# A change to a kernel

A Trainium2 kernel in Tile for eight cores. Each change is traced through the code before it is run; then its result is given, and at the end why.

## The inputs

From the reference program:

~~~python
kernel_name = 'mk_sandwich_d2_jaxref_r8_e1bb50'
~~~

The reference program's inputs, by name, type and shape, before any split over the cores:

~~~text
L0_attn_data: bfloat16 [2, 1024, 128]
L0_attn_W_qkv: bfloat16 [128, 3072]
L0_attn_b_qkv: bfloat16 [3072]
L0_attn_W_out: bfloat16 [1024, 128]
L0_attn_b_out: bfloat16 [128]
L0_ffn_enc_W: bfloat16 [128, 256]
L0_ffn_enc_b: bfloat16 [256]
L0_ffn_s2c_W: bfloat16 [256, 64]
L0_ffn_s2c_b: bfloat16 [64]
L0_ffn_rW1: bfloat16 [64, 64]
L0_ffn_rb1: bfloat16 [64]
L0_ffn_rW2: bfloat16 [64, 8]
L0_ffn_rb2: bfloat16 [8]
L0_ffn_We1: bfloat16 [8, 64, 128]
L0_ffn_be1: bfloat16 [8, 128]
L0_ffn_We2: bfloat16 [8, 128, 64]
L0_ffn_be2: bfloat16 [8, 64]
L0_ffn_c2s_W: bfloat16 [64, 256]
L0_ffn_c2s_b: bfloat16 [256]
L0_ffn_dec_W: bfloat16 [256, 128]
L0_ffn_dec_b: bfloat16 [128]
L0_ffn_ln_g: bfloat16 [128]
L0_ffn_ln_b: bfloat16 [128]
L1_attn_w_qkv: bfloat16 [384, 128]
L1_attn_b_qkv: bfloat16 [384]
L1_attn_w_o: bfloat16 [128, 128]
L1_attn_b_o: bfloat16 [128]
L1_ffn_Wr: bfloat16 [128, 8]
L1_ffn_W1: bfloat16 [8, 128, 512]
L1_ffn_b1: bfloat16 [8, 512]
L1_ffn_W2: bfloat16 [8, 512, 128]
L1_ffn_b2: bfloat16 [8, 128]
~~~

## The kernel

This version passes the check below.

~~~python
import numpy as np
import ml_dtypes
import concourse.bass as bass
import concourse.tile as tile
from concourse import mybir
F32 = mybir.dt.float32
BF = mybir.dt.bfloat16
HF = mybir.dt.float16
I32 = mybir.dt.int32
U32 = mybir.dt.uint32
AF = mybir.ActivationFunctionType
ALU = mybir.AluOpType
AX = mybir.AxisListType
PSUM = bass.MemoryType.PSUM
def input_shard_spec():
    return {"L0_attn_data": ("core_a", None, None)}
SAFE = 60.0
def kernel(tc, ins, outs):
    nc = tc.nc
    out = outs[0]
    x = ins["L0_attn_data"]
    eye = np.eye(128, dtype=np.float32)
    hm = (np.arange(128)[:, None] % 8 == np.arange(128)[None, :] % 8).astype(np.float32)
    c_ident = nc.inline_tensor(eye.astype(np.float16), name="own_ident")
    blk = (np.arange(128)[:, None] // 32 == np.arange(4)[None, :]).astype(np.float32)
    c_misc = nc.inline_tensor(np.concatenate([eye, hm, blk], axis=1).astype(ml_dtypes.bfloat16), name="own_misc")
    with (
        tc.tile_pool(name="wp", bufs=1) as wp,
        tc.tile_pool(name="wk", bufs=2) as wk,
        tc.tile_pool(name="sm", bufs=4) as sm,
    ):
        def row1(ap):
            return ap.rearrange("(a n) -> a n", a=1)
        xk = wp.tile([128, 8, 128], BF, name="xk")
        xs = x[0].rearrange("(p b) d -> p b d", p=128)
        for hh, eng in ((0, nc.sync), (1, nc.scalar)):
            eng.dma_start(out=xk[:, hh * 4:hh * 4 + 4, :], in_=xs[:, hh * 4:hh * 4 + 4, :])
        pid = nc.partition_id()
        grp = pid // 4
        qi = pid % 4
        wqkv = wp.tile([128, 3, 256], BF, name="wqkv")
        nc.sync.dma_start(
            out=wqkv[:],
            in_=ins["L0_attn_W_qkv"][:, :].rearrange("d (s c) -> d s c", s=3)[:, :, bass.ds(qi * 256, 256)],
        )
        ident = wp.tile([128, 128], HF, name="ident")
        nc.sync.dma_start(out=ident[:], in_=c_ident[:, :])
        bq = ins["L0_attn_b_qkv"]
        bcolb = wp.tile([128, 2], BF, name="bcolb")
        nc.sync.dma_start(out=bcolb[:], in_=bq[0:1024].rearrange("(n w) -> w n", w=128)[:, bass.ds(qi * 2, 2)])
        bvb = wp.tile([128, 4, 64], BF, name="bvb")
        nc.sync.dma_start(
            out=bvb[:].rearrange("p h d -> p (h d)"), in_=row1(bq[2048:3072])[:, bass.ds(qi * 256, 256)].to_broadcast([128, 256]),
        )
        dum = wp.tile([1, 4], F32, name="dum")
        ones = wp.tile([1, 256], BF, name="ones")
        nc.gpsimd.memset(ones[:], 1.0)
        wrm = wp.tile([128, 512], HF, name="wrm")
        nc.gpsimd.memset(wrm[:], 0.0)
        vA = wp.tile([128, 8, 4, 65], HF, name="vA")
        nc.gpsimd.memset(vA[:, :, :, 64:65], 1.0)
        nc.scalar.activation(dum[0:1, 0:1], ones[0:1, 0:1], AF.Exp)
        mhalf = wp.tile([128, 4], F32, name="mhalf")
        nc.gpsimd.memset(mhalf[:], -0.5)
        wout = wp.tile([128, 2, 128], BF, name="wout")
        wo_all = ins["L0_attn_W_out"][:, :].rearrange("(j p) d -> p j d", p=128)
        nc.sync.dma_start(out=wout[:], in_=wo_all[:, bass.ds(qi * 2, 2), :])
        misc = wp.tile([128, 260], BF, name="misc")
        nc.sync.dma_start(out=misc[:], in_=c_misc[:, :])
        identb = misc[:, 0:128]
        hmask = misc[:, 128:256]
        blk32 = misc[:, 256:260]
        xo = wp.tile([128, 2, 128], BF, name="xo")
        nc.sync.dma_start(
            out=xo[:],
            in_=x[0].rearrange("(p q b) d -> p q b d", p=128, q=4)[:, bass.ds(qi, 1), :, :],
        )
        rows = wp.tile([1, 2048], BF, name="rows")
        ro = {}
        o = 0
        def addrow(key, ap, n):
            nonlocal o
            ro[key] = (o, n)
            nc.sync.dma_start(out=rows[0:1, o:o + n], in_=ap)
            o += n
        def R(key, i=0, w=None):
            a, n = ro[key]
            w = n if w is None else w
            return rows[0:1, a + i * w:a + i * w + w]
        addrow("b_out", row1(ins["L0_attn_b_out"][:]), 128)
        addrow("enc_b", row1(ins["L0_ffn_enc_b"][:]), 256)
        addrow("s2c_b", row1(ins["L0_ffn_s2c_b"][:]), 64)
        addrow("be2", ins["L0_ffn_be2"][:, :].rearrange("(a e) m -> a (e m)", a=1), 512)
        addrow("c2s_b", row1(ins["L0_ffn_c2s_b"][:]), 256)
        addrow("dec_b", row1(ins["L0_ffn_dec_b"][:]), 128)
        addrow("b1qkv", row1(ins["L1_attn_b_qkv"][:]), 384)
        addrow("b_o", row1(ins["L1_attn_b_o"][:]), 128)
        b2 = wp.tile([128, 128], BF, name="b2")
        g32 = wp.tile([128, 2, 32], HF, name="g32")
        encw = wp.tile([128, 256], BF, name="encw")
        s2cw = wp.tile([128, 2, 64], BF, name="s2cw")
        rw1 = wp.tile([128, 64], BF, name="rw1")
        rw2 = wp.tile([65, 8], BF, name="rw2")
        we1 = wp.tile([128, 8, 128], BF, name="we1")
        we2 = wp.tile([128, 8, 64], BF, name="we2")
        c2sw = wp.tile([128, 256], BF, name="c2sw")
        decw = wp.tile([128, 2, 128], BF, name="decw")
        lng = wp.tile([128, 2, 128], BF, name="lng")
        wqkv1 = wp.tile([128, 3, 128], BF, name="wqkv1")
        wo1 = wp.tile([128, 128], BF, name="wo1")
        wr = wp.tile([128, 8], BF, name="wr")
        w1 = wp.tile([128, 8, 512], HF, name="w1")
        w1a = wp.tile([128, 8, 512], BF, name="w1a")
        w1b = wp.tile([128, 8, 512], BF, name="w1b")
        w2 = wp.tile([128, 8, 4, 128], BF, name="w2")
        send = wp.tile([128, 8, 258], HF, name="send")
        recv = wp.tile([128, 8, 258], HF, name="recv")
        wall = wp.tile([128, 3072], BF, name="wall")
        woall = wp.tile([64, 16, 128], BF, name="woall")
        ball = wp.tile([1, 3072], BF, name="ball")
        def late_loads():
            q = nc.sync
            for t in (rw1, we1):
                nc.gpsimd.memset(t[64:128], 0.0)
            q.dma_start(out=wall[:], in_=ins["L0_attn_W_qkv"][:, :])
            q.dma_start(out=woall[:], in_=ins["L0_attn_W_out"][:, :].rearrange("(h p) d -> p h d", p=64))
            q.dma_start(out=ball[:], in_=row1(bq[:]))
            q.dma_start(out=encw[:], in_=ins["L0_ffn_enc_W"][:, :])
            q.dma_start(out=s2cw[:], in_=ins["L0_ffn_s2c_W"][:, :].rearrange("(j p) d -> p j d", p=128))
            q.dma_start(out=rw1[0:64, :], in_=ins["L0_ffn_rW1"][:, :])
            q.dma_start(out=rw1[64:65, :], in_=row1(ins["L0_ffn_rb1"][:]))
            q.dma_start(out=rw2[0:64, :], in_=ins["L0_ffn_rW2"][:, :])
            q.dma_start(out=rw2[64:65, :], in_=row1(ins["L0_ffn_rb2"][:]))
            q.dma_start(out=we1[0:64, :, :], in_=ins["L0_ffn_We1"][:, :, :].rearrange("e m h -> m e h"))
            q.dma_start(out=we1[64:65, :, :].rearrange("a e h -> a (e h)"), in_=ins["L0_ffn_be1"][:, :].rearrange("(a e) h -> a (e h)", a=1))
            q.dma_start(out=we2[:], in_=ins["L0_ffn_We2"][:, :, :].rearrange("e h m -> h e m"))
            for a in range(2):
                q.dma_start(out=c2sw[a * 64:(a + 1) * 64, :], in_=ins["L0_ffn_c2s_W"][:, :])
            q.dma_start(out=decw[:], in_=ins["L0_ffn_dec_W"][:, :].rearrange("(j p) d -> p j d", p=128))
            for i, k in enumerate(("L0_ffn_ln_g", "L0_ffn_ln_b")):
                q.dma_start(out=lng[:, i, :], in_=row1(ins[k][:]).to_broadcast([128, 128]))
            q.dma_start(out=wqkv1[:], in_=ins["L1_attn_w_qkv"][:, :].rearrange("(j p) d -> p j d", p=128))
            q.dma_start(out=wo1[:], in_=ins["L1_attn_w_o"][:, :])
            q.dma_start(out=wr[:], in_=ins["L1_ffn_Wr"][:, :])
            W1 = ins["L1_ffn_W1"]
            q.dma_start(out=w1a[1:128, :, :], in_=W1[:, 1:128, :].rearrange("e d h -> d e h"))
            q.dma_start(out=w1a[0:1, :, :].rearrange("a e h -> a (e h)"), in_=ins["L1_ffn_b1"][:, :].rearrange("(a e) h -> a (e h)", a=1))
            nc.gpsimd.memset(ct[64:128, :], 0.0)
            nc.gpsimd.memset(ct[64:65, :], 1.0)
            nc.gpsimd.memset(rt[64:65, :], 1.0)
            nc.gpsimd.memset(g32[:], 0.0)
            nc.gpsimd.memset(b2[:], 0.0)
            for k in range(4):
                q.dma_start(out=b2[k * 32:k * 32 + 8, :], in_=ins["L1_ffn_b2"][:, :])
            nc.gpsimd.memset(w1b[0:1, :, :], 0.0)
            q.dma_start(out=w1b[1:128, :, :], in_=W1[:, 0:1, :].rearrange("e a h -> a e h").to_broadcast([127, 8, 512]))
            for e in range(8):
                nc.gpsimd.tensor_tensor(w1[:, e, :], w1a[:, e, :], w1b[:, e, :], ALU.subtract)
            q.dma_start(out=w2[:], in_=ins["L1_ffn_W2"][:, :, :].rearrange("e (n p) d -> p e n d", p=128))
        ct = wp.tile([128, 256], HF, name="ct")
        rt = wp.tile([65, 256], HF, name="rt")
        iota = wp.tile([128, 8], U32, name="iota")
        nc.gpsimd.iota(iota[:], [[1, 8]], base=0, channel_multiplier=0)
        def moments(src, n, tag):
            st = sm.tile([128, n, 6], F32, name="st_" + tag)
            mv = sm.tile([128, n, 2], F32, name="mv_" + tag)
            for b in range(n):
                nc.vector.bn_stats(st[:, b, :], src(b))
            for b in range(n):
                nc.vector.bn_aggr(mv[:, b, :], st[:, b, :])
            return mv
        def rsqrt(var, n, tag):
            rs = sm.tile([128, n], F32, name="rs_" + tag)
            v = sm.tile([128, n], F32, name="v_" + tag)
            nc.vector.tensor_scalar(v[:], var, 1e-5, None, ALU.add)
            nc.gpsimd.tensor_tensor(rs[:], v[:], mhalf[:, 0:n], ALU.pow)
            return rs
        def stats(src, n, tag):
            mv = moments(src, n, tag)
            return mv, rsqrt(mv[:, :, 1], n, tag)
        def norm(dst, src, mv, rs, b):
            nc.vector.tensor_scalar(dst, src, mv[:, b, 0:1], rs[:, b:b + 1], ALU.subtract, ALU.mult)
        ET = mybir.EngineType
        order = tc.manual_schedule(engines={ET.PE, ET.Activation, ET.DVE, ET.Pool})
        order.__enter__()
        pool_y = tc.tile_pool(name="psY", bufs=1, space=PSUM)
        psY = pool_y.__enter__()
        with (
            tc.tile_pool(name="psS", bufs=2, space=PSUM) as psS,
            tc.tile_pool(name="psO", bufs=1, space=PSUM) as psO,
            tc.tile_pool(name="psP", bufs=2, space=PSUM) as psP,
            tc.tile_pool(name="pp", bufs=3) as pp,
        ):
            def keep_warm(n):
                t = psP.tile([128, 512], F32, name="warm0", tag="p")
                for i in range(n):
                    nc.tensor.matmul(t[:], wrm[:, 0:128], wrm[:])
            xnT = wp.tile([128, 1024], HF, name="xnT")
            keep_warm(9)
            st01 = [stats(lambda b: xk[:, g * 4 + b, :], 4, "a%d" % g) for g in range(2)]
            bcol = wp.tile([128, 2], F32, name="bcol")
            nc.gpsimd.tensor_copy(bcol[:], bcolb[:])
            nc.gpsimd.memset(send[:], 0.0)
            qT = wp.tile([128, 4, 2, 256], HF, name="qT")
            kT = wp.tile([128, 2, 1024], HF, name="kT")
            def proj_k(j, g, eng):
                k_ps = psP.tile([128, 512], F32, name="k_ps", tag="p")
                nc.tensor.matmul(k_ps[:], wqkv[:, 1, j * 128:(j + 1) * 128], xnT[:, g * 512:(g + 1) * 512])
                if eng == 0:
                    nc.scalar.copy(kT[:, j, g * 512:(g + 1) * 512], k_ps[:])
                else:
                    nc.vector.tensor_copy(kT[:, j, g * 512:(g + 1) * 512], k_ps[:])
            xns, tps = [], []
            for g in range(2):
                mv, rs = st01[g]
                xn = wp.tile([128, 4, 128], HF, name="xn%d" % g)
                nmr = sm.tile([128, 1], F32, name="nmr%d" % g)
                nc.vector.scalar_tensor_tensor(nmr[:], mv[:, 3, 0:1], -1.0, rs[:, 3:4], ALU.mult, ALU.mult)
                for b in range(3):
                    norm(xn[:, b, :], xk[:, g * 4 + b, :], mv, rs, b)
                nc.scalar.activation(xn[:, 3, :], xk[:, g * 4 + 3, :], AF.Identity, bias=nmr[:], scale=rs[:, 3:4])
                tp = psP.tile([128, 512], HF, name="tp", tag="p")
                for b in (0, 1, 3, 2):
                    if g == 1 and b == 3:
                        proj_k(0, 0, 0)
                    nc.tensor.transpose(tp[:, b * 128:(b + 1) * 128], xn[:, b, :], ident[:])
                if g == 0:
                    keep_warm(4)
                    nc.scalar.copy(xnT[:, 0:512], tp[:])
                else:
                    nc.vector.tensor_copy(xnT[:, 512:1024], tp[:])
            def chunk(c):
                return (qi + (1 + c)) % 4 if c < 3 else qi
            def proj_q(c, j):
                q_ps = psP.tile([128, 256], F32, name="q_ps", tag="p")
                nc.tensor.matmul(q_ps[:], wqkv[:, 0, j * 128:(j + 1) * 128], xnT[:, bass.ds(chunk(c) * 256, 256)])
                nc.vector.tensor_scalar(qT[:, c, j, :], q_ps[:], bcol[:, j:j + 1], None, ALU.add)
            def proj_v(k2):
                ps, tag = ((psY, "yps"), (psO, "ops"), (psP, "p"), (psP, "p"))[k2]
                v_ps = ps.tile([128, 2, 4, 64], F32, name="v_ps", tag=tag)
                for k in range(2):
                    kb = k2 * 2 + k
                    nc.tensor.matmul(v_ps[:, k, :, :], xnT[:, kb * 128:(kb + 1) * 128], wqkv[:, 2, :])
                nc.vector.tensor_tensor(
                    vA[:, k2 * 2:k2 * 2 + 2, :, 0:64], v_ps[:], bvb[:].unsqueeze(1).to_broadcast([128, 2, 4, 64]), ALU.add,
                )
            S, P, O, Y, ON, OT = {}, {}, {}, {}, {}, {}
            def emit_S(g, dummies=0):
                u, cc = divmod(g, 4)
                c, j = divmod(u, 2)
                t = S[g] = psS.tile([128, 2, 2, 256], F32, name="S")
                for i in range(dummies):
                    nc.tensor.matmul(t[:, 0, :, :].rearrange("p k q -> p (k q)"), wrm[:, 0:128], wrm[:])
                for k in range(2):
                    kb = cc * 2 + k
                    for h in range(2):
                        nc.tensor.matmul(
                            t[:, h, k, :],
                            kT[h * 64:(h + 1) * 64, j, kb * 128:(kb + 1) * 128],
                            qT[h * 64:(h + 1) * 64, c, j, :],
                        )
            def emit_exp(g):
                u, cc = divmod(g, 4)
                if cc == 0:
                    P[u] = pp.tile([128, 2, 8, 256], BF, name="P")
                nc.scalar.activation(P[u][:, :, cc * 2:cc * 2 + 2, :], S.pop(g)[:], AF.Exp, scale=0.125)
            def emit_AV(g):
                u, cc = divmod(g, 4)
                c, j = divmod(u, 2)
                if cc == 0:
                    O[u] = psO.tile([128, 4, 65], F32, name="ops", tag="ops")
                for k in range(2):
                    kb = cc * 2 + k
                    for h in range(2):
                        for qb in range(2):
                            nc.tensor.matmul(
                                O[u][:, qb * 2 + h, :],
                                P[u][:, h, kb, qb * 128:(qb + 1) * 128],
                                vA[:, kb, j * 2 + h, :],
                                start=(kb == 0 and h == 0 and qb == 0), stop=(kb == 7), skip_group_check=True,
                            )
            def post1(u):
                ops = O.pop(u)
                ri = sm.tile([128, 4], F32, name="ri")
                nc.vector.reciprocal(ri[:], ops[:, :, 64])
                on = ON[u] = wk.tile([128, 4, 64], HF, name="on")
                nc.vector.tensor_tensor(on[:], ops[:, :, 0:64], ri[:].unsqueeze(2).to_broadcast([128, 4, 64]), ALU.mult)
            def post2(u, ps=None, tag="p"):
                on = ON.pop(u)
                tp = (ps or psP).tile([128, 256], HF, name="otp", tag=tag)
                for qb in range(2):
                    nc.tensor.transpose(tp[:, qb * 128:(qb + 1) * 128], on[:, qb * 2:qb * 2 + 2, :].rearrange("p a b -> p (a b)"), ident[:])
                oT = OT[u] = wk.tile([128, 256], HF, name="oT")
                nc.vector.tensor_copy(oT[:], tp[:])
            def post3(u):
                c, j = divmod(u, 2)
                oT = OT.pop(u)
                if j == 0:
                    Y[c] = psY.tile([128, 2, 128], F32, name="yps", tag="yps")
                for qb in range(2):
                    nc.tensor.matmul(
                        Y[c][:, qb, :], oT[:, qb * 128:(qb + 1) * 128], wout[:, j, :],
                        start=(j == 0 and qb == 0), stop=(j == 1), skip_group_check=True,
                    )
                if j == 1 and c < 3:
                    nc.vector.tensor_copy(
                        send[:, bass.ds(grp * 4 + chunk(c), 1), 0:256].rearrange("p a f -> p (a f)"),
                        Y[c][:].rearrange("p a b -> p (a b)"),
                    )
            mq = wp.tile([128, 4, 2], F32, name="mq")
            mm = wp.tile([128, 4], F32, name="mm")
            def bound_q(c):
                nc.vector.tensor_reduce(mq[:, c, :], qT[:, c, :, :], axis=AX.X, op=ALU.max, apply_absolute_value=True)
            mk = wp.tile([128, 2, 2], F32, name="mk")
            def bound_k(j, i):
                nc.vector.tensor_reduce(
                    mk[:, i, j:j + 1], kT[:, j, i * 512:(i + 1) * 512], axis=AX.X, op=ALU.max, apply_absolute_value=True,
                )
            hsel = wp.tile([128, 2], F32, name="hsel")
            nc.gpsimd.memset(hsel[:], 0.0)
            nc.gpsimd.memset(hsel[0:64, 0:1], 1.0)
            nc.gpsimd.memset(hsel[64:128, 1:2], 1.0)
            onec = wp.tile([128, 1], F32, name="onec")
            nc.gpsimd.memset(onec[:], 1.0)
            msq = wp.tile([128, 2, 4], F32, name="msq")
            def bound1():
                nc.vector.tensor_reduce(mm[:, 0:2], mq[:].rearrange("p c j -> p j c"), axis=AX.X, op=ALU.max)
                nc.vector.tensor_tensor(mm[:, 2:4], mk[:, 0, :], mk[:, 1, :], ALU.max)
                for i in range(2):
                    nc.vector.scalar_tensor_tensor(msq[:, i, :], mm[:], hsel[:, i:i + 1], mm[:], ALU.mult, ALU.mult)
            def bound2():
                nrm = psP.tile([1, 2, 4], F32, name="nrm", tag="p")
                nc.tensor.matmul(nrm[:].rearrange("a i c -> a (i c)"), onec[:], msq[:].rearrange("p i c -> p (i c)"))
                qn = sm.tile([1, 2, 2], F32, name="qn")
                nc.vector.tensor_copy(qn[:], nrm[:, :, 0:2])
                prod = sm.tile([1, 2, 2], F32, name="prod")
                nc.vector.tensor_tensor(prod[:], qn[:], nrm[:, :, 2:4], ALU.mult)
                ok = sm.tile([1, 4], F32, name="okf")
                nc.vector.tensor_scalar(ok[:], prod[:].rearrange("a i c -> a (i c)"), (8.0 * SAFE) ** 2, None, ALU.is_le)
                allok = sm.tile([1, 1], F32, name="allok")
                nc.vector.tensor_reduce(allok[:], ok[:], axis=AX.X, op=ALU.min)
                nc.vector.tensor_scalar(
                    send[0:1, :, 256:257].rearrange("a s f -> a (s f)"), allok[:].to_broadcast([1, 8]), -1.0, 1.0, ALU.mult, ALU.add,
                )
            def add_recv():
                yf = Y[3][:].rearrange("p a b -> p (a b)")
                for b in range(2):
                    nc.tensor.matmul(Y[3][:, b, :], ones[0:1, 0:128], R("b_out"), start=False, stop=False, skip_group_check=True)
                for s in range(4):
                    nc.tensor.matmul(
                        yf, ident[:], recv[:, bass.ds(grp * 4 + s, 1), 0:256].rearrange("p a f -> p (a f)"),
                        start=False, stop=False, skip_group_check=True,
                    )
            def exchange():
                with tc.collective(replica_groups=[list(range(8))], shared_outs=[recv[:]], sems=1) as cc:
                    (rsem,) = cc.sems
                    cc.remote_dma_broadcast_einops(recv[:], send[:], remote_sem=rsem, rearrange="R p S f -> S p R f")
                    cc.wait_inc(rsem, 16, acquire=[recv[:]])
            w1T = wp.tile([128, 3, 128], BF, name="w1T")
            woT = wp.tile([128, 128], BF, name="woT")
            wop = wp.tile([128, 128], BF, name="wop")
            def prep_l1():
                tw = psP.tile([128, 3, 128], BF, name="tw", tag="p")
                for s in range(3):
                    nc.tensor.transpose(tw[:, s, :], wqkv1[:, s, :], identb)
                nc.scalar.copy(w1T[:], tw[:])
                nc.gpsimd.tensor_copy(wop[:].rearrange("d (j h) -> d h j", h=8), wo1[:].rearrange("d (h j) -> d h j", h=8))
                two = psP.tile([128, 128], BF, name="two", tag="p")
                nc.tensor.transpose(two[:], wop[:], identb)
                nc.scalar.copy(woT[:], two[:])
            nmx = wp.tile([128, 2], F32, name="nmx")
            vxe = wp.tile([128, 2], F32, name="vxe")
            xo64 = wp.tile([128, 2, 128], F32, name="xo64")
            def stats_xo():
                mvx = moments(lambda b: xo[:, b, :], 2, "xo")
                nc.vector.tensor_scalar(nmx[:], mvx[:, :, 0], -1.0, None, ALU.mult)
                nc.vector.tensor_scalar(vxe[:], mvx[:, :, 1], 1e-5, None, ALU.add)
                nc.vector.tensor_scalar(xo64[:], xo[:], 1.0 / 64, None, ALU.mult)
            fill = {g: [] for g in range(40)}
            proj_q(0, 0)
            proj_k(0, 1, 0)
            proj_v(0)
            proj_v(1)
            emit_S(0)
            emit_S(1)
            proj_q(0, 1)
            proj_k(1, 0, 1)
            fill[0] += [lambda: proj_v(2), late_loads]
            fill[1] += [lambda: proj_v(3)]
            fill[2] += [lambda: proj_k(1, 1, 1)]
            av = {30: 31}
            for a in range(30):
                av[a] = a // 2 * 2 + 2
            for u in range(7):
                fill[4 * u + 4] += [lambda u=u: post1(u)]
                fill[4 * u + 6] += [lambda u=u: post2(u)]
                fill[4 * u + 8 if u < 6 else 31] += [lambda u=u: post3(u)]
            for c, j, st in ((1, 0, 5), (1, 1, 7), (2, 0, 11), (2, 1, 15), (3, 0, 19), (3, 1, 21)):
                fill[st] += [lambda c=c, j=j: proj_q(c, j)]
            for st, j, i in ((11, 0, 0), (13, 0, 1), (14, 1, 0), (15, 1, 1)):
                fill[st] += [lambda j=j, i=i: bound_k(j, i)]
            for st, c in ((17, 0), (19, 1), (21, 2), (23, 3)):
                fill[st] += [lambda c=c: bound_q(c)]
            fill[25] += [bound1]
            fill[26] += [bound2]
            fill[27] += [stats_xo]
            fill[28] += [exchange]
            for g in range(32):
                emit_exp(g)
                first = g < 4
                if first:
                    emit_S(g + 2)
                for f in fill[g] if g < 2 else []:
                    f()
                for a in range(31):
                    if av[a] == g:
                        emit_AV(a)
                for f in fill[g] if g >= 2 else []:
                    f()
                if not first and g < 30:
                    emit_S(g + 2)
            emit_AV(31)
            flag = wp.tile([1, 1], I32, name="flag")
            nc.vector.tensor_reduce(flag[:], recv[0:1, :, 256], axis=AX.X, op=ALU.max)
            post1(7)
            prep_l1()
            add_recv()
            yps = Y[3]
        unsafe = nc.values_load(
            flag[0:1, 0:1], min_val=0, max_val=1, skip_runtime_bounds_check_because="the flag is a maximum over zeros and ones",
        )
        with tc.If(unsafe != 0):
            with (
                tc.tile_pool(name="fbS", bufs=1, space=PSUM) as fbS,
                tc.tile_pool(name="fbP", bufs=2, space=PSUM) as fbP,
                tc.tile_pool(name="fbO", bufs=1, space=PSUM) as fbO,
                tc.tile_pool(name="fbs", bufs=2) as fbs,
                tc.tile_pool(name="fb1", bufs=1) as fb1,
            ):
                nc.vector.memset(ON[7][:], 0.0)
                for b in range(2):
                    nc.tensor.matmul(yps[:, b, :], ones[0:1, 0:128], R("b_out"), start=(b == 0), stop=False, skip_group_check=True)
                with tc.For_i(0, 16) as h:
                    qh = fb1.tile([64, 256], F32, name="qh")
                    kh = fb1.tile([64, 1024], F32, name="kh")
                    vh = fb1.tile([128, 8, 64], BF, name="vh")
                    t = fbP.tile([64, 256], F32, name="fq", tag="f")
                    nc.tensor.matmul(t[:], ball[0:1, bass.ds(h * 64, 64)], ones[0:1, :], start=True, stop=False)
                    nc.tensor.matmul(t[:], wall[:, bass.ds(h * 64, 64)], xnT[:, bass.ds(qi * 256, 256)], start=False, stop=True)
                    nc.vector.tensor_copy(qh[:], t[:])
                    for g in range(2):
                        t = fbP.tile([64, 512], F32, name="fk", tag="f")
                        nc.tensor.matmul(t[:], wall[:, bass.ds(h * 64 + 1024, 64)], xnT[:, g * 512:(g + 1) * 512])
                        nc.vector.tensor_copy(kh[:, g * 512:(g + 1) * 512], t[:])
                    t = fbP.tile([128, 8, 64], F32, name="fv", tag="f")
                    for kb in range(8):
                        nc.tensor.matmul(t[:, kb, :], ones[0:1, 0:128], ball[0:1, bass.ds(h * 64 + 2048, 64)], start=True, stop=False)
                        nc.tensor.matmul(t[:, kb, :], xnT[:, kb * 128:(kb + 1) * 128], wall[:, bass.ds(h * 64 + 2048, 64)], start=False, stop=True)
                    nc.vector.tensor_copy(vh[:], t[:])
                    for b in range(2):
                        sc = fbS.tile([128, 1024], F32, name="fsc")
                        for g in range(2):
                            nc.tensor.matmul(sc[:, g * 512:(g + 1) * 512], qh[:, b * 128:(b + 1) * 128], kh[:, g * 512:(g + 1) * 512])
                        mx = fbs.tile([128, 1], F32, name="fmx")
                        nc.vector.tensor_reduce(mx[:], sc[:], axis=AX.X, op=ALU.max)
                        nm = fbs.tile([128, 1], F32, name="fnm")
                        nc.vector.tensor_scalar(nm[:], mx[:], -0.125, None, ALU.mult)
                        pr = fbs.tile([128, 1024], HF, name="fpr")
                        ssum = fbs.tile([128, 1], F32, name="fsum")
                        nc.scalar.activation(pr[:], sc[:], AF.Exp, bias=nm[:], scale=0.125, accum_out=ssum[:])
                        ri = fbs.tile([128, 1], F32, name="fri")
                        nc.vector.reciprocal(ri[:], ssum[:])
                        pt = fbs.tile([128, 8, 128], HF, name="fpt")
                        for g in range(2):
                            t = fbP.tile([128, 4, 128], HF, name="ftp", tag="f")
                            for kb in range(4):
                                nc.tensor.transpose(t[:, kb, :], pr[:, (g * 4 + kb) * 128:(g * 4 + kb + 1) * 128], ident[:])
                            nc.vector.tensor_copy(pt[:, g * 4:g * 4 + 4, :], t[:])
                        o = fbO.tile([128, 64], F32, name="fo")
                        for kb in range(8):
                            nc.tensor.matmul(o[:], pt[:, kb, :], vh[:, kb, :], start=(kb == 0), stop=(kb == 7))
                        on = fbs.tile([128, 64], HF, name="fon")
                        nc.vector.tensor_scalar(on[:], o[:], ri[:], None, ALU.mult)
                        t = fbP.tile([64, 128], HF, name="fot", tag="f")
                        nc.tensor.transpose(t[:], on[:], ident[:])
                        ot = fbs.tile([64, 128], HF, name="fotS")
                        nc.vector.tensor_copy(ot[:], t[:])
                        nc.tensor.matmul(
                            yps[:, b, :], ot[:], woall[:, bass.ds(h, 1), :].rearrange("p a d -> p (a d)"),
                            start=False, stop=False, skip_group_check=True,
                        )
        if True:
            nc.scalar.activation(dum[0:1, 1:2], ones[0:1, 0:1], AF.Sigmoid)
            n4 = wp.tile([128, 2, 128], HF, name="n4")
            nc.gpsimd.memset(n4[:, :, 0:1], 1.0)
            def warm(t, n, src=None):
                src = wrm if src is None else src
                for i in range(n):
                    nc.tensor.matmul(t, src[:, 0:t.shape[0]], src[:, 0:t.shape[1]])
            def mid(y, base, tag, n=None, during=None):
                X, nm, ve, X64 = base
                mv = moments(lambda b: y[:, b, :], 2, tag)
                def col(name):
                    return sm.tile([128, 2], F32, name=name + "_" + tag)
                v, rs, rv, nmu, cov, vv, ve2, rs2, nm2 = [col(k) for k in ("v", "rs", "rv", "nmu", "cov", "vv", "ve", "rs2", "nm2")]
                nc.vector.tensor_scalar(v[:], mv[:, :, 1], 1e-5, None, ALU.add)
                nc.gpsimd.tensor_tensor(rs[:], v[:], mhalf[:, 0:2], ALU.pow)
                nc.vector.tensor_scalar(nmu[:], mv[:, :, 0], -1.0, None, ALU.mult)
                nc.vector.reciprocal(rv[:], v[:])
                junk = wk.tile([128, 2, 128], BF, name="junk")
                def covar(b):
                    nc.vector.scalar_tensor_tensor(
                        junk[:, b, :], y[:, b, :], mv[:, b, 0:1], X64[:, b, :], ALU.subtract, ALU.mult, accum_out=cov[:, b:b + 1],
                    )
                covar(0)
                nc.vector.tensor_tensor(vv[:], mv[:, :, 1], rv[:], ALU.mult)
                covar(1)
                if during is not None:
                    during(junk[:].rearrange("p b d -> p (b d)"))
                nc.vector.tensor_tensor(vv[:], vv[:], ve[:], ALU.add)
                for b in range(2):
                    nc.vector.scalar_tensor_tensor(ve2[:, b:b + 1], cov[:, b:b + 1], rs[:, b:b + 1], vv[:, b:b + 1], ALU.mult, ALU.add)
                nc.gpsimd.tensor_tensor(rs2[:], ve2[:], mhalf[:, 0:2], ALU.pow)
                for b in range(2):
                    nc.vector.scalar_tensor_tensor(nm2[:, b:b + 1], nmu[:, b:b + 1], rs[:, b:b + 1], nm[:, b:b + 1], ALU.mult, ALU.add)
                xx = wp.tile([128, 2, 128], F32, name="x_" + tag)
                for b in range(2):
                    nc.vector.scalar_tensor_tensor(xx[:, b, :], y[:, b, :], rs[:, b:b + 1], X[:, b, :], ALU.mult, ALU.add)
                last = n is not None
                lo = 1 if last else 0
                if last:
                    x64 = wk.tile([128, 2, 128], F32, name="xc")
                    for b in range(2):
                        nc.scalar.activation(x64[:, b, :], xx[:, b, :], AF.Identity, bias=nm2[:, b:b + 1])
                if n is None:
                    n = wk.tile([128, 2, 128], HF, name="n_" + tag)
                for b in range(2):
                    nc.vector.tensor_scalar(n[:, b, lo:], xx[:, b, lo:], nm2[:, b:b + 1], rs2[:, b:b + 1], ALU.add, ALU.mult)
                if not last:
                    x64 = wk.tile([128, 2, 128], F32, name="x64_" + tag)
                    nc.scalar.activation(x64[:], xx[:], AF.Copy, scale=1.0 / 64)
                return (xx, nm2, ve2, x64), n, rs2
        def transposed(ps, n, tag, fill=None):
            tp = ps.tile([128, 256], HF, name="tp_" + tag, tag="a")
            nT = wk.tile([128, 256], HF, name="nT_" + tag)
            for b in range(2):
                nc.tensor.transpose(tp[:, b * 128:(b + 1) * 128], n[:, b, :], ident[:])
            nc.vector.tensor_copy(nT[:], tp[:])
            if fill is not None:
                warm(fill, 3)
            return nT
        def gates(lg, dt, tag, sigmoid, between=lambda: None):
            mx = sm.tile([128, 2, 8], F32, name="mx_" + tag)
            ix = sm.tile([128, 2, 8], U32, name="ix_" + tag)
            for b in range(2):
                nc.vector.max(mx[:, b, :], lg[:, b, :])
            d = sm.tile([128, 2], F32, name="d_" + tag)
            nc.vector.scalar_tensor_tensor(d[:], mx[:, :, 0], -1.0, mx[:, :, 1], ALU.mult, ALU.subtract)
            for b in range(2):
                nc.vector.max_index(ix[:, b, :], mx[:, b, :], lg[:, b, :])
            if not sigmoid:
                nc.vector.tensor_scalar(d[:], d[:], 0.5, None, ALU.mult)
            t = sm.tile([128, 2, 8], F32, name="t_" + tag)
            between()
            for b in range(2):
                nc.scalar.activation(
                    t[:, b, :], lg[:, b, :], AF.Sigmoid if sigmoid else AF.Tanh, bias=d[:, b:b + 1], scale=2.0 if sigmoid else 1.0,
                )
            e = sm.tile([128, 2, 2, 8], F32, name="e_" + tag)
            nc.vector.tensor_tensor(
                e[:], iota[:].unsqueeze(1).unsqueeze(1).to_broadcast([128, 2, 2, 8]),
                ix[:, :, 0:2].unsqueeze(3).to_broadcast([128, 2, 2, 8]), ALU.is_equal,
            )
            m = sm.tile([128, 2, 8], F32, name="m_" + tag)
            nc.vector.tensor_tensor(m[:], e[:, :, 0, :], e[:, :, 1, :], ALU.add)
            g = sm.tile([128, 2, 8], dt, name="g_" + tag)
            if sigmoid:
                nc.vector.tensor_tensor(g[:], t[:], m[:], ALU.mult)
            else:
                nc.vector.tensor_scalar(m[:], m[:], 0.5, None, ALU.mult)
                nc.vector.scalar_tensor_tensor(g[:], t[:], 1.0, m[:], ALU.add, ALU.mult)
            return g
        on1 = ones[0:1, 0:128]
        with (
            tc.tile_pool(name="psA", bufs=2, space=PSUM) as psA,
            tc.tile_pool(name="psB", bufs=2, space=PSUM) as psB,
            tc.tile_pool(name="psH", bufs=2, space=PSUM) as psH,
            tc.tile_pool(name="psW2", bufs=1, space=PSUM) as psW,
        ):
            wt = psW.tile([128, 256], F32, name="warm_c")
            post2(7, psA, "a")
            warm(wt[:], 4)
            post3(7)
            warm(wt[:], 7)
            enc = [psB.tile([128, 256], F32, name="enc%d" % i, tag="b") for i in range(2)]
            for i in range(2):
                nc.tensor.matmul(enc[i][:], R("enc_b", i, 128), ones[0:1, :], start=True, stop=False)
            sp = [wk.tile([128, 256], HF, name="sp%d" % i) for i in range(2)]
            eos = []
            for hf in range(2):
                eo = psH.tile([128, 2, 4, 64], F32, name="eo", tag="h")
                for b in range(2):
                    nc.tensor.matmul(eo[:, b, :, :], on1, R("be2", hf, 256), start=(b == 0), stop=False, skip_group_check=True)
                eos.append(eo)
            ct_ps = psA.tile([64, 256], F32, name="ct_ps", tag="a")
            nc.tensor.matmul(ct_ps[:], R("s2c_b"), ones[0:1, :], start=True, stop=False)
            b1, n2, _ = mid(yps, (xo, nmx, vxe, xo64), "a", during=lambda t: warm(wt[:], 9, t))
            n2T = transposed(psA, n2, "c", wt[:])
            for i in range(2):
                nc.tensor.matmul(enc[i][:], encw[:, i * 128:(i + 1) * 128], n2T[:], start=False, stop=True)
                nc.scalar.activation(sp[i][:], enc[i][:], AF.Sigmoid)
            warm(wt[:], 3)
            for i in range(2):
                nc.tensor.matmul(ct_ps[:], s2cw[:, i, :], sp[i][:], start=False, stop=(i == 1))
            nc.vector.tensor_copy(ct[0:64, :], ct_ps[:])
            r_ps = psA.tile([64, 256], F32, name="r_ps", tag="a")
            warm(wt[:], 5)
            nc.tensor.matmul(r_ps[:], rw1[:], ct[:])
            nc.scalar.activation(rt[0:64, :], r_ps[:], AF.Tanh)
            hT = wk.tile([128, 8, 256], HF, name="hT")
            hp = []
            def emit_h0(e2):
                ps, tag = (psY, "yps") if e2 == 2 else (psB, "b")
                h_ps = ps.tile([128, 2, 256], F32, name="h_ps", tag=tag)
                for e in range(2):
                    nc.tensor.matmul(h_ps[:, e, :], we1[:, e2 * 2 + e, :], ct[:])
                hp.append(h_ps)
            def relu(e2):
                if e2 == 0:
                    nc.vector.tensor_scalar(hT[:, 0:2, :], hp[0][:], 0.0, None, ALU.max)
                else:
                    nc.scalar.activation(hT[:, e2 * 2:e2 * 2 + 2, :], hp[e2][:], AF.Relu)
            emit_h0(0)
            relu(0)
            emit_h0(1)
            relu(1)
            lg = psA.tile([128, 2, 8], F32, name="lg", tag="a")
            for b in range(2):
                nc.tensor.matmul(lg[:, b, :], rt[:, b * 128:(b + 1) * 128], rw2[:])
            emit_h0(2)
            emit_h0(3)
            g = gates(lg, HF, "m0", True, lambda: relu(2))
            relu(3)
            of_ps = psA.tile([128, 256], F32, name="of_ps", tag="a")
            eg = wk.tile([128, 2, 8, 64], HF, name="eg")
            for hf in range(2):
                if hf == 1:
                    smp = [ps.tile([128, 256], F32, name="sm%d" % i, tag=tag) for i, (ps, tag) in enumerate(((psB, "b"), (psY, "yps")))]
                    for i in range(2):
                        nc.tensor.matmul(smp[i][:], R("c2s_b", i, 128), ones[0:1, :], start=True, stop=False)
                    warm(wt[:], 2)
                for b in range(2):
                    for e in range(4):
                        nc.tensor.matmul(
                            eos[hf][:, b, e, :], hT[:, hf * 4 + e, b * 128:(b + 1) * 128], we2[:, hf * 4 + e, :],
                            start=False, stop=True, skip_group_check=True,
                        )
                for b in range(2):
                    nc.vector.tensor_tensor(
                        eg[:, b, hf * 4:hf * 4 + 4, :], eos[hf][:, b, :, :],
                        g[:, b, hf * 4:hf * 4 + 4].unsqueeze(2).to_broadcast([128, 4, 64]), ALU.mult,
                    )
            warm(wt[:], 4)
            for hf in range(2):
                for b in range(2):
                    for e in range(hf * 4, hf * 4 + 4, 2):
                        nc.tensor.matmul(
                            of_ps[:, b * 128:(b + 1) * 128], eg[:, b, e:e + 2, :].rearrange("p a m -> p (a m)"), ident[:],
                            start=(hf == 0 and b == 0 and e == 0), stop=(e == 6), skip_group_check=True,
                        )
            of = wk.tile([128, 256], HF, name="of")
            nc.vector.tensor_copy(of[:], of_ps[:])
            sp2 = [wk.tile([128, 256], HF, name="sp2%d" % i) for i in range(2)]
            de_ps = psA.tile([128, 2, 128], F32, name="de_ps", tag="a")
            for b in range(2):
                nc.tensor.matmul(de_ps[:, b, :], on1, R("dec_b"), start=(b == 0), stop=False, skip_group_check=True)
            warm(wt[:], 2)
            for i in range(2):
                nc.tensor.matmul(smp[i][:], c2sw[:, i * 128:(i + 1) * 128], of[:], start=False, stop=True)
                nc.scalar.activation(sp2[i][:], smp[i][:], AF.Sigmoid)
            warm(wt[:], 2)
            for i in range(2):
                for b in range(2):
                    nc.tensor.matmul(de_ps[:, b, :], sp2[i][:, b * 128:(b + 1) * 128], decw[:, i, :], start=False, stop=(i == 1), skip_group_check=True)
            kvp = [psB.tile([128, 256], F32, name="kv%d" % b, tag="b") for b in range(2)]
            for b in range(2):
                nc.tensor.matmul(kvp[b][:], on1, R("b1qkv")[:, 128:384], start=True, stop=False)
            q_ps = psH.tile([128, 256], F32, name="q1_ps", tag="h")
            nc.tensor.matmul(q_ps[:], R("b1qkv")[:, 0:128], ones[0:1, :], start=True, stop=False)
            y1_ps = psH.tile([128, 2, 128], F32, name="y1_ps", tag="h")
            for b in range(2):
                nc.tensor.matmul(y1_ps[:, b, :], on1, R("b_o"), start=(b == 0), stop=False, skip_group_check=True)
            warm(wt[:], 24)
            de = wk.tile([128, 2, 128], F32, name="de")
            nc.scalar.activation(de[:], de_ps[:], AF.Sigmoid)
            nc.scalar.activation(dum[0:1, 2:3], de[0:1, 0, 0:1], AF.Gelu)
            mv, rs = stats(lambda b: de[:, b, :], 2, "d")
            w = wk.tile([128, 2, 128], F32, name="w")
            z = wk.tile([128, 2, 128], F32, name="z")
            for b in range(2):
                nc.vector.scalar_tensor_tensor(w[:, b, :], de[:, b, :], mv[:, b, 0:1], lng[:, 0, :], ALU.subtract, ALU.mult)
            for b in range(2):
                nc.vector.scalar_tensor_tensor(z[:, b, :], w[:, b, :], rs[:, b:b + 1], lng[:, 1, :], ALU.mult, ALU.add)
            b2x, n3, _ = mid(z, b1, "b", during=lambda t: warm(wt[:], 13, t))
            n3T = transposed(psA, n3, "f", wt[:])
            kv = [wk.tile([128, 256], HF, name="kvs%d" % b) for b in range(2)]
            for b in range(2):
                nc.tensor.matmul(kvp[b][:], n3T[:, b * 128:(b + 1) * 128], w1T[:, 1:3, :].rearrange("p a b -> p (a b)"), start=False, stop=True)
            nc.scalar.copy(kv[0][:], kvp[0][:])
            nc.vector.tensor_copy(kv[1][:], kvp[1][:])
            nc.tensor.matmul(q_ps[:], w1T[:, 0, :], n3T[:], start=False, stop=True)
            q1 = wk.tile([128, 256], HF, name="q1")
            KV_ps = psA.tile([128, 128], F32, name="KV_ps", tag="a")
            for b in range(2):
                nc.tensor.matmul(KV_ps[:], kv[b][:, 128:256], kv[b][:, 0:128], start=(b == 0), stop=(b == 1))
            KVf = wk.tile([128, 128], HF, name="KVf")
            nc.vector.scalar_tensor_tensor(KVf[:], KV_ps[:], 1.0 / 64, hmask, ALU.mult, ALU.mult)
            nc.scalar.activation(q1[:], q_ps[:], AF.Copy, scale=64.0)
            G_ps = psA.tile([128, 128], F32, name="G_ps", tag="a")
            warm(wt[:], 3)
            nc.tensor.matmul(G_ps[:], KVf[:], woT[:])
            warm(wt[:], 12)
            G = wk.tile([128, 128], HF, name="G")
            nc.vector.tensor_copy(G[:], G_ps[:])
            Ga = wp.tile([128, 8, 128], HF, name="Ga")
            with tc.collective(replica_groups=[list(range(8))], shared_outs=[Ga[:]], sems=1) as cc:
                (gsem,) = cc.sems
                cc.remote_dma_broadcast_einops(Ga[:], G[:], remote_sem=gsem, repeat="R p f -> S p R f")
                cc.wait_inc(gsem, 16, acquire=[Ga[:]])
            for b in range(2):
                for s in range(4):
                    nc.tensor.matmul(
                        y1_ps[:, b, :], q1[:, b * 128:(b + 1) * 128],
                        Ga[:, bass.ds(grp * 4 + s, 1), :].rearrange("p a f -> p (a f)"),
                        start=False, stop=(s == 3), skip_group_check=True,
                    )
            warm(wt[:], 26)
            b3, _, n4rs = mid(y1_ps, b2x, "g", n4)
        pool_y.__exit__(None, None, None)
        with (
            tc.tile_pool(name="psG", bufs=3, space=PSUM) as psG,
            tc.tile_pool(name="gp", bufs=4) as gp,
            tc.tile_pool(name="psE", bufs=2, space=PSUM) as psE,
        ):
            n4l = wk.tile([128, 2, 128], HF, name="n4l")
            n4c = b3[3]
            def low(b):
                nc.vector.scalar_tensor_tensor(n4l[:, b, :], n4c[:, b, :], n4rs[:, b:b + 1], n4[:, b, :], ALU.mult, ALU.subtract)
            low(0)
            n4T = transposed(psE, n4, "h")
            low(1)
            acc = wp.tile([128, 2, 128], F32, name="acc")
            def emit_h(e):
                h = psG.tile([128, 4, 256], F32, name="h1", tag="g")
                for n in range(4):
                    nc.tensor.matmul(h[:, n, :], w1[:, e, n * 128:(n + 1) * 128], n4T[:])
                return h
            def emit_gelu(h):
                ge = gp.tile([128, 4, 256], HF, name="ge")
                nc.scalar.activation(ge[:], h[:], AF.Gelu)
                return ge
            def emit_y(e, ge):
                ye = psE.tile([128, 4 if e == 3 else 2, 128], F32, name="ye", tag="a")
                for b in range(2):
                    for n in range(4):
                        nc.tensor.matmul(ye[:, b, :], ge[:, n, b * 128:(b + 1) * 128], w2[:, e, n, :], start=(n == 0), stop=(n == 3))
                if e == 3:
                    for b in range(2):
                        nc.tensor.matmul(ye[:, 2 + b, :], gD[:, b, :, :].rearrange("p k r -> p (k r)"), b2[:])
                for b in range(2):
                    if e == 0:
                        nc.vector.tensor_scalar(acc[:, b, :], ye[:, b, :], g1[:, b, e:e + 1], None, ALU.mult)
                    else:
                        nc.vector.scalar_tensor_tensor(acc[:, b, :], ye[:, b, :], g1[:, b, e:e + 1], acc[:, b, :], ALU.mult, ALU.add)
                if e == 3:
                    nc.vector.tensor_tensor(acc[:], ye[:, 2:4, :], acc[:], ALU.add)
            ges = {}
            ges[0] = emit_gelu(emit_h(0))
            tpl = psE.tile([128, 256], HF, name="tp_l", tag="a")
            n4lT = wk.tile([128, 256], HF, name="nT_l")
            for b in range(2):
                nc.tensor.transpose(tpl[:, b * 128:(b + 1) * 128], n4l[:, b, :], ident[:])
            nc.vector.tensor_copy(n4lT[:], tpl[:])
            h1 = emit_h(1)
            lg1 = psE.tile([128, 2, 8], F32, name="lg1", tag="a")
            for b in range(2):
                for a, nT in enumerate((n4T, n4lT)):
                    nc.tensor.matmul(lg1[:, b, :], nT[:, b * 128:(b + 1) * 128], wr[:], start=(a == 0), stop=(a == 1))
            ges[1] = emit_gelu(h1)
            g1 = gates(lg1, F32, "m1", False)
            ges[2] = emit_gelu(emit_h(2))
            gT = wk.tile([128, 2, 32], HF, name="gT")
            gD = wk.tile([128, 2, 4, 32], HF, name="gD")
            xf = wk.tile([128, 2, 128], F32, name="xf")
            for e in range(8):
                emit_y(e, ges.pop(e))
                if e < 5:
                    ges[e + 3] = emit_gelu(emit_h(e + 3))
                if e == 1:
                    nc.vector.tensor_copy(g32[:, :, 0:8], g1[:])
                    nc.vector.transpose(gT[:].rearrange("p b c -> p (b c)"), g32[:].rearrange("p b c -> p (b c)"))
                    nc.vector.tensor_tensor(
                        gD[:], gT[:].unsqueeze(2).to_broadcast([128, 2, 4, 32]),
                        blk32.unsqueeze(1).unsqueeze(3).to_broadcast([128, 2, 4, 32]), ALU.mult,
                    )
                    sh = sm.tile([128, 2], F32, name="sh")
                    nc.vector.tensor_tensor(sh[:], b3[1][:], nmx[:], ALU.subtract)
                    for b in range(2):
                        nc.vector.tensor_scalar(xf[:, b, :], b3[0][:, b, :], sh[:, b:b + 1], None, ALU.add)
            mv, rs = stats(lambda b: acc[:, b, :], 2, "i")
            ac = wk.tile([128, 2, 128], F32, name="ac")
            for b in range(2):
                nc.vector.tensor_scalar(ac[:, b, :], acc[:, b, :], mv[:, b, 0:1], None, ALU.subtract)
            x4 = wp.tile([128, 2, 128], BF, name="x4")
            for b in range(2):
                nc.vector.scalar_tensor_tensor(x4[:, b, :], ac[:, b, :], rs[:, b:b + 1], xf[:, b, :], ALU.mult, ALU.add)
            xa = wp.tile([128, 8, 256], BF, name="xa")
            xf4 = x4[:].rearrange("p b d -> p (b d)")
            quarters = [slice(i * 32, i * 32 + 32) for i in range(4)]
            ov = out.rearrange("n (p b) d -> p n (b d)", p=128)
            with tc.collective(replica_groups=[list(range(8))], shared_outs=[xa[:]], sems=4) as cc:
                for h, sem in zip(quarters, cc.sems):
                    cc.remote_dma_broadcast_einops(xa[h], xf4[h], remote_sem=sem, repeat="R p f -> S p R f")
                for i, (h, sem) in enumerate(zip(quarters, cc.sems)):
                    cc.wait_inc(sem, 16, acquire=[xa[h]])
                    (nc.sync, nc.scalar)[i % 2].dma_start(
                        out=ov[h], in_=xa[h].rearrange("p (n r) f -> p n (r f)", n=2),
                    )
        order.__exit__(None, None, None)
~~~

## The check

Each version is built for the chip and then run in the instruction-level simulator with its race detector on. The run must end, and the outputs must be finite and agree with the reference within bounds. A version can fail by a data race, a semaphore race, a deadlock, NaN or inf, wrong values, a read of memory that it has not written, or a refusal by the build. The simulator fills memory that was never written with NaN and refuses most reads of bytes that still belong to an earlier tile. Tile gives a tile its slot at its first write; tiles of one tag take their slots in the order in which the code first writes them, while other ready work may be reordered; a deadlock over slots is found when the kernel is built.

## Change 1, to the kernel above

~~~diff
--- before.py
+++ after.py
@@ -342,10 +342,11 @@
                 nc.vector.tensor_scalar(
                     send[0:1, :, 256:257].rearrange("a s f -> a (s f)"), allok[:].to_broadcast([1, 8]), -1.0, 1.0, ALU.mult, ALU.add,
                 )
+            def add_bout():
+                for b in range(2):
+                    nc.tensor.matmul(Y[3][:, b, :], ones[0:1, 0:128], R("b_out"), start=False, stop=False, skip_group_check=True)
             def add_recv():
                 yf = Y[3][:].rearrange("p a b -> p (a b)")
-                for b in range(2):
-                    nc.tensor.matmul(Y[3][:, b, :], ones[0:1, 0:128], R("b_out"), start=False, stop=False, skip_group_check=True)
                 for s in range(4):
                     nc.tensor.matmul(
                         yf, ident[:], recv[:, bass.ds(grp * 4 + s, 1), 0:256].rearrange("p a f -> p (a f)"),
@@ -359,13 +360,12 @@
             w1T = wp.tile([128, 3, 128], BF, name="w1T")
             woT = wp.tile([128, 128], BF, name="woT")
             wop = wp.tile([128, 128], BF, name="wop")
-            def prep_l1():
-                tw = psP.tile([128, 3, 128], BF, name="tw", tag="p")
+            def prep_l1(ps, tag):
+                tw = ps.tile([128, 3, 128], BF, name="tw", tag=tag)
                 for s in range(3):
                     nc.tensor.transpose(tw[:, s, :], wqkv1[:, s, :], identb)
                 nc.scalar.copy(w1T[:], tw[:])
-                nc.gpsimd.tensor_copy(wop[:].rearrange("d (j h) -> d h j", h=8), wo1[:].rearrange("d (h j) -> d h j", h=8))
-                two = psP.tile([128, 128], BF, name="two", tag="p")
+                two = ps.tile([128, 128], BF, name="two", tag=tag)
                 nc.tensor.transpose(two[:], wop[:], identb)
                 nc.scalar.copy(woT[:], two[:])
             nmx = wp.tile([128, 2], F32, name="nmx")
@@ -423,8 +423,8 @@
             flag = wp.tile([1, 1], I32, name="flag")
             nc.vector.tensor_reduce(flag[:], recv[0:1, :, 256], axis=AX.X, op=ALU.max)
             post1(7)
-            prep_l1()
-            add_recv()
+            add_bout()
+            nc.gpsimd.tensor_copy(wop[:].rearrange("d (j h) -> d h j", h=8), wo1[:].rearrange("d (h j) -> d h j", h=8))
             yps = Y[3]
         unsafe = nc.values_load(
             flag[0:1, 0:1], min_val=0, max_val=1, skip_runtime_bounds_check_because="the flag is a maximum over zeros and ones",
@@ -438,6 +438,7 @@
                 tc.tile_pool(name="fb1", bufs=1) as fb1,
             ):
                 nc.vector.memset(ON[7][:], 0.0)
+                nc.vector.memset(recv[:, :, 0:256], 0.0)
                 for b in range(2):
                     nc.tensor.matmul(yps[:, b, :], ones[0:1, 0:128], R("b_out"), start=(b == 0), stop=False, skip_group_check=True)
                 with tc.For_i(0, 16) as h:
@@ -589,9 +590,10 @@
         ):
             wt = psW.tile([128, 256], F32, name="warm_c")
             post2(7, psA, "a")
-            warm(wt[:], 4)
+            add_recv()
             post3(7)
-            warm(wt[:], 7)
+            prep_l1(psA, "a")
+            warm(wt[:], 5)
             enc = [psB.tile([128, 256], F32, name="enc%d" % i, tag="b") for i in range(2)]
             for i in range(2):
                 nc.tensor.matmul(enc[i][:], R("enc_b", i, 128), ones[0:1, :], start=True, stop=False)
~~~

### Trace

1. Hunks in diff order.
 - `add_bout` is split out of `add_recv`: two bias matmuls into `Y[3]` (psY, one bank), operands `ones` and `rows`.
 - `prep_l1(ps, tag)`: `tw` and `two` take a pool and tag, and the gpsimd copy into `wop` leaves the function.
 - After `post1(7)`: `add_bout()` and the `wop` copy replace `prep_l1()` and `add_recv()`.
 - In the fallback branch: a new DVE memset of `recv[:, :, 0:256]`, fp16 in SBUF.
 - After the branch: `post2(7, psA, "a")`, `add_recv()`, `post3(7)`, `prep_l1(psA, "a")`, `warm(wt[:], 5)`. Eleven warm matmuls become five.

2. Is the accumulation in `Y[3]` still whole on the usual path? `post3(6)` sits in `fill[31]`. It has j=0, so qb=0 has `start=True` and qb=1 does not. The first matmul clears the has_written bits of the whole 2 KiB bank and writes columns 0:128; the second finds its bits clear and overwrites 128:256. This is the rule the Trainium skill gives under PSUM. `add_bout` comes after `emit_AV(31)` and `post1(7)`, so all 256 columns have their bits set and it adds. `add_recv` adds four slices over 256 columns, then `post3(7)` (j=1) adds with `start=False`. The terms are the same set as before: own j=0, bias, four recv slices, own j=1. Only the place of the recv terms moved.

3. Does anything clear that bank in between? The psY pool stays open until `pool_y.__exit__`, and its next "yps" tile is `h_ps` for e2=2, well after `mid` reads `yps`. The transposes of `otp`, `tw` and `two` clear bits only in their own banks, which belong to psA. Nothing else starts a group in the psY bank on the usual path.

4. On the fallback path, `add_recv` now runs after the branch, where it formerly ran before and was overwritten by the branch's `start=(b == 0)` matmul. Would the partial sums be counted twice? The branch computes all 16 heads into `yps`. Later, recv is read as `recv[..., 0:256]`, which the new memset set to zero, so identity times zero adds 0. An infinity that unsafe exponentials put there is erased also. `ON[7]` is zeroed, so `oT` is zero and `post3(7)` adds 0. The memset spans all eight slots, and `grp * 4 + s` runs over 0..3 or 4..7, so all four read slices are covered. The values hold.

5. Is the memset of `recv` ordered against its neighbours? The writers are peers' remote writes, closed by `cc.wait_inc(rsem, 16, acquire=[recv[:]])`, after which DVE's `flag` reduce reads `recv[0:1, :, 256]`. The branch is entered only on `flag`, hence after the arrival. Column 256 is not in the memset. Each core sends to `recv` once only; the later collectives use `Ga` and `xa`. The PE read after the branch is a tracked read-after-write on a pool tile, for which Tile emits the wait. On the untaken path PE needs the acquire of the collective, which Tile tracks in the same way.
 The memset is legal for DVE: fp16, SBUF, one tile, 128 partitions, inner run 256.

6. Slots of psA tag "a", bufs=2, in code order: `otp` slot 0, `tw` slot 1, `two` slot 0, `ct_ps` slot 1, `tp_c` slot 0, then `r_ps` and `lg`.
 - `two` waits for the DVE copy into `oT`. That copy follows the `otp` transposes, and PE's `post3(7)` already waited for it.
 - `ct_ps` waits for ACT's `nc.scalar.copy(w1T[:], tw[:])`. On ACT this follows only the `dum` Sigmoid, and `tw` depends on PE transposes issued earlier.
 - `tp_c` waits for the `woT` copy, which needs `two`, which is earlier on PE.
 - `r_ps` waits for the copy `ct[0:64, :]`, which precedes it, as `ct_ps` is finished by then.
 Every wait points to something earlier in the written order on every engine. No cycle forms.

7. Could the manual order of engines make a cycle through `wop`? The gpsimd copy is issued before the branch and needs only the `wo1` load from `late_loads` (`fill[0]`). It depends on nothing after the branch. Gpsimd's later work (memset of `n4`, the pow in `mid`) follows it. `two`'s transpose reads `wop` under the same name, with all 128 columns written by the permuted view `d (j h) -> d h j`. Gpsimd touches SBUF only here, so its ban on PSUM is respected.

8. Types and sizes. `tw` is 3·128 bf16 = 768 B and `two` 256 B, each below the bank. The transposes keep the bf16 input type, with even unit-step runs. Banks after the branch: psA 2, psB 2, psH 2, psW 1, psY 1, which is 8 as before. Inside the branch: fbS 2, fbP 2, fbO 1, psY 1, which is 6.

9. Readers of moved results: `w1T` is first read by the `kvp` matmuls and `woT` by `G_ps`, both long after `prep_l1`. `wqkv1` is loaded in `late_loads`. No reader of `w1T` or `woT` sits in the branch. `prep_l1`, `add_recv` and `wop` are Python names of the kernel function, so use after the inner `with` is valid; `psP` no longer appears in `prep_l1`, so no closed pool is used. `Y[3]` lives in the still open psY.

10. Dynamic index: `recv[:, bass.ds(grp * 4 + s, 1), 0:256]` is a PE moving operand evaluated after an If. `Ga` uses the same expression on PE after that If, and `grp` comes from `nc.partition_id()` taken at the start, so no value is born inside the branch. In range: at most 4+3 = 7 of 8.

11. Removed warm matmuls: `wt` is scratch which `mid`'s `during` and later calls write; nothing reads it. The first write of `wt` moves to after `prep_l1`, in its own single-slot pool. No wait hung on the removed ones. The fewer dummies touch speed only.

12. Precision: the sum is fp32 in PSUM, and the order bias, recv, own is unchanged.

13. Weighing: no ordering gap, slot cycle or miscount appeared. The riskiest new access is the delayed PE read of `recv` after the branch that may have zeroed it. It is closed by `nc.vector.memset(recv[:, :, 0:256], 0.0)` together with the acquire in `exchange`. Remaining doubt is how the builder carries the collective's acquire across the If, which is not printed. The forecast is a pass.

Verdict before the run: it passes the check (chance of passing: 90 in 100).

### Result

The version passed the check.

## Why change 1 passed

A near version read memory that it had not written, or went out of bounds:

~~~text
concourse.bass_interp.WorkerFailure: Worker process crashed during simulation: 1 (exit code 1), 2 (exit code 1), 3 (exit code 1), 4 (exit code 1), 5 (exit code 1), 6 (exit code 1), 7 (exit code 1), 8 (exit code 1)
Worker 1 raised RuntimeError: Attempt to read data for sbuf tensor wo1_158 (id: 32) accessed memory that's uninitialized
(The other workers' errors are in this exception's `raised`, and on stderr.)
~~~

From that version to this one:

~~~diff
--- before.py
+++ after.py
@@ -361,5 +361,4 @@
             woT = wp.tile([128, 128], BF, name="woT")
             wop = wp.tile([128, 128], BF, name="wop")
-            nc.gpsimd.tensor_copy(wop[:].rearrange("d (j h) -> d h j", h=8), wo1[:].rearrange("d (h j) -> d h j", h=8))
             def prep_l1(ps, tag):
                 tw = ps.tile([128, 3, 128], BF, name="tw", tag=tag)
@@ -426,4 +425,5 @@
             post1(7)
             add_bout()
+            nc.gpsimd.tensor_copy(wop[:].rearrange("d (j h) -> d h j", h=8), wo1[:].rearrange("d (h j) -> d h j", h=8))
             yps = Y[3]
         unsafe = nc.values_load(
~~~

The easiest place to break was the copy into `wop`, which left `prep_l1`. It reads `wo1`, and `wo1` is filled only by `q.dma_start(out=wo1[:], in_=ins["L1_attn_w_o"][:, :])` inside `late_loads`. That function is merely defined early; it is traced when `fill[0]` is called in the `for g in range(32)` loop.

The passing version writes the copy after `add_bout()`, behind that loop, so the load is already traced and the copy depends on it.

The near version had the same copy beside `wop = wp.tile(...)`, ahead of the loop. No writer of `wo1` had been traced by then, so nothing made the copy wait for the load, and the message names `wo1_158` as uninitialized. The diff moves only that line. The rule comes from the code and the message: a read depends only on writes traced before it.

The second risk is `add_recv`, now behind the `If`. The branch sums all 16 heads into `yps`, and `nc.vector.memset(recv[:, :, 0:256], 0.0)` makes the later four recv matmuls add zero there. That remote data precedes the read follows from `acquire=[recv[:]]`, which makes this core's later reads wait. Whether a run took the branch is not shown.

On a chip. No chip run of this version is shown, and a pass in the simulator leaves that open.

The trace in hindsight. Step 7 decided it: the copy "needs only the `wo1` load from `late_loads` (`fill[0]`)" and stands after that call; the near run confirms that this placement matters. Steps 4 and 5 close the recv risk from the code.

One step is false in part. Step 12 says "the order bias, recv, own is unchanged"; on the usual path that relative order does hold, but the fallback differs: the recv terms formerly came before the branch and were overwritten there; now the branch adds bias and heads, and `add_recv` adds the recv zeros after it. The sum is unaffected.

The bank count of step 8 recounts correctly: 8 after the branch, 6 inside. The pass settles step 13's doubt about the acquire across the If for the simulator only.

To carry over. When a read is moved out of a helper that is called late, find where the load that fills its source is actually called, not where its function is defined, and check that the read is still written after that call.
